# Shorter start-up for the AdaLN-FFN kernel: whole-tile first stencils on three engines in borrowed buffers, fewer input DMAs, weight folding one step earlier

A Trainium2 kernel in raw Bass, reviewed for correctness before it was run.

## The reference

~~~python
import numpy as np
import jax
import jax.numpy as jnp
def _softmax(x, axis=-1):
    return jax.nn.softmax(x, axis=axis)
def _gelu(x):
    return jax.nn.gelu(x, approximate=True)
def _silu(x):
    return jax.nn.silu(x)
def _sigmoid(x):
    return jax.nn.sigmoid(x)
def _layernorm(x, axis=-1, eps=1e-05):
    m = jnp.mean(x, axis=axis, keepdims=True)
    v = jnp.var(x, axis=axis, keepdims=True)
    return (x - m) / jnp.sqrt(v + eps)
def _scatter_add(tgt, idx, src, axis=0):
    return tgt.at[idx].add(src)
def _segment_sum(src, seg, n):
    return jax.ops.segment_sum(src, seg, n)
kernel_name = 'mk_adaln_ffn_d1_seqx_r2_a35757'
def setup_inputs(seed: int=0):
    np.random.seed(seed)
    _w = jnp.asarray
    def _rec_inputs():
        import jax
        import jax.numpy as jnp
        _rk = jax.random.key(seed)
        x = 0.5 + 0.2887 * jax.random.normal(jax.random.fold_in(_rk, 1), (8, 1024, 512), jnp.float32)
        _lenS = 1024 - jax.random.randint(jax.random.fold_in(_rk, 7), (8,), 0, max(1, 1024 // 4) + 1, jnp.int32)
        _lenS2 = 1024 - jax.random.randint(jax.random.fold_in(_rk, 8), (8,), 0, max(1, 1024 // 4) + 1, jnp.int32)
        condB_zX = jax.random.uniform(jax.random.fold_in(_rk, 11), (8,), jnp.float32, 0.0, 0.983423)
        condB_zY = jax.random.uniform(jax.random.fold_in(_rk, 12), (8,), jnp.float32, 0.0, 0.979075)
        condB_zR = jax.random.uniform(jax.random.fold_in(_rk, 13), (8,), jnp.float32, 0.0, 0.9968)
        return (x, condB_zX, condB_zY, condB_zR)
    x, condB_zX, condB_zY, condB_zR = _rec_inputs()
    def _L0_cond_setup():
        import jax, jax.numpy as jnp
        import numpy as np
        key = jax.random.key(seed)
        k1, k2, k3, k4 = jax.random.split(key, 4)
        B, H, W = (64, 512, 512)
        return {'y': jax.random.uniform(k1, (B, H, W), dtype=jnp.float32), 'zX': jax.random.uniform(k2, (B, 1), dtype=jnp.float32), 'zY': jax.random.uniform(k3, (B, 1), dtype=jnp.float32), 'zR': jax.random.uniform(k4, (B, 1), dtype=jnp.float32), 'dx': 1, 'dy': 1}
    _L0_cond_all = _L0_cond_setup()
    _L0_cond_in = {k: v for k, v in _L0_cond_all.items() if k in ()}
    del _L0_cond_all
    def _L0_ffn_setup():
        import jax, jax.numpy as jnp
        import numpy as np
        LORA_DIM = 16
        LORA_TOKEN_INDEX = 1
        B, S, D, H = (4, 1024, 512, 2048)
        key = jax.random.key(seed)
        ks = jax.random.split(key, 6)
        x = jax.random.normal(ks[0], (B, S, D), dtype=jnp.float32)
        W1 = jax.random.normal(ks[1], (H, D), dtype=jnp.float32) * 0.02
        b1 = jnp.zeros((H,), dtype=jnp.float32)
        W2 = jax.random.normal(ks[2], (D, H), dtype=jnp.float32) * 0.02
        b2 = jnp.zeros((D,), dtype=jnp.float32)
        scale = jnp.asarray(0.001, dtype=jnp.float32)
        return {'x': x, 'W1': W1, 'b1': b1, 'W2': W2, 'b2': b2, 'scale': scale}
    _L0_ffn_all = _L0_ffn_setup()
    _L0_ffn_in = {k: v for k, v in _L0_ffn_all.items() if k in ('W1', 'b1', 'W2', 'b2', 'scale')}
    del _L0_ffn_all
    return {'x': x, 'condB_zX': condB_zX, 'condB_zY': condB_zY, 'condB_zR': condB_zR, 'L0_ffn_W1': _L0_ffn_in['W1'], 'L0_ffn_b1': _L0_ffn_in['b1'], 'L0_ffn_W2': _L0_ffn_in['W2'], 'L0_ffn_b2': _L0_ffn_in['b2'], 'L0_ffn_scale': _L0_ffn_in['scale']}
def reference(x, condB_zX, condB_zY, condB_zR, L0_ffn_W1, L0_ffn_b1, L0_ffn_W2, L0_ffn_b2, L0_ffn_scale):
    import jax
    import jax.numpy as jnp
    def _L0_cond_ref(y, zX, zY, zR, dx, dy):
        import jax, jax.numpy as jnp
        import numpy as np
        yp_x = jnp.pad(y, ((0, 0), (0, 0), (1, 1)), mode='reflect')
        lap_x = (yp_x[:, :, :-2] - 2.0 * y + yp_x[:, :, 2:]) / (dx * dx)
        yp_y = jnp.pad(y, ((0, 0), (1, 1), (0, 0)), mode='reflect')
        lap_y = (yp_y[:, :-2, :] - 2.0 * y + yp_y[:, 2:, :]) / (dy * dy)
        du_dt = zX[:, :, None] * lap_x + zY[:, :, None] * lap_y + zR[:, :, None] * y * (1.0 - y)
        return du_dt
    def _L0_ffn_ref(x, W1, b1, W2, b2, scale):
        import jax, jax.numpy as jnp
        import numpy as np
        LORA_DIM = 16
        LORA_TOKEN_INDEX = 1
        B, S, D, H = (4, 1024, 512, 2048)
        Bx, Sx, Dx = x.shape
        Hx = W1.shape[0]
        lt = jax.lax.dynamic_slice_in_dim(x, LORA_TOKEN_INDEX, LORA_DIM, axis=1)
        even = lt[:, ::2, :]
        odd = lt[:, 1::2, :]
        m1 = (even[:, :4, :, None] * odd[:, :4, None, :]).reshape(Bx, Hx, Dx)
        m2 = (even[:, 4:, :, None] * odd[:, 4:, None, :]).reshape(Bx, Dx, Hx)
        h = jnp.einsum('bsd,hd->bsh', x, W1) + scale * jnp.einsum('bsd,bhd->bsh', x, m1) + b1
        h = jax.nn.gelu(h, approximate=False)
        out = jnp.einsum('bsh,oh->bso', h, W2) + scale * jnp.einsum('bsh,boh->bso', h, m2) + b2
        return out
    x = x + _L0_ffn_ref(_L0_cond_ref(x, condB_zX[:, None], condB_zY[:, None], condB_zR[:, None], 1, 1), L0_ffn_W1, L0_ffn_b1, L0_ffn_W2, L0_ffn_b2, L0_ffn_scale)
    return x
_drawn_inputs = setup_inputs
def setup_inputs(seed=0):
    import zlib
    import numpy as np
    out = dict(_drawn_inputs(seed))
    spreads = {'L0_ffn_b1': (0.0, 0.1), 'L0_ffn_b2': (0.0, 0.1)}
    factors = {'condB_zR': 3.461}
    for name, (base, spread) in spreads.items():
        noise = np.random.default_rng([zlib.crc32(name.encode()), seed]).standard_normal(out[name].shape)
        drawn = base * np.exp(spread * noise) if base else spread * noise
        out[name] = jnp.asarray(drawn.astype(out[name].dtype))
    for name, factor in factors.items():
        out[name] = (out[name] * factor).astype(out[name].dtype)
    return out
~~~

## The kernel before

This version passed the check below.

~~~python
import concourse.bass as bass
from concourse import mybir
from contextlib import ExitStack
def adaln_ffn_kernel(nc: bass.Bass, xT, x, zX, zY, zR, w1, b1, w2, b2, scale, out):
    f32 = mybir.dt.float32
    f32r = mybir.dt.float32r
    ALU = mybir.AluOpType
    ACT = mybir.ActivationFunctionType
    B, S, D = 8, 1024, 512
    NH = 2 * B
    NK = 16
    G = NH * NK
    NP = 8
    NST = 3
    DRAM_EP = nc.dram_tensor("ep_scratch", (B * 8, D), f32, kind="Internal").ap()
    def w_step(n):
        b, k = divmod(n, NK)
        return k - 2 if b == 0 else 16 * (2 * b - 1) + 2 + int(1.75 * k)
    def p_step(m):
        H, n = divmod(m, NP)
        return -1 if H == 0 else 16 * (H - 1) + 1 + int(1.7 * n)
    def sc_step(b):
        return -1 if b == 0 else 16 * (2 * b - 2) + 6
    ctx = ExitStack()
    with ctx:
        def sb(name, shape, dt=f32):
            return ctx.enter_context(nc.sbuf_tensor(name, shape, dt))
        def sem(name):
            return ctx.enter_context(nc.semaphore(name))
        Wh = sb("Wh", [128, NK, 1024], f32r)
        Wl = sb("Wl", [128, NK, 1024], f32r)
        yh = sb("yh", [128, 2, 4, 512], f32r)
        yl = sb("yl", [128, 2, 4, 512], f32r)
        gh = sb("gh", [128, 2, 512], f32r)
        gl = sb("gl", [128, 2, 512], f32r)
        stg = sb("stg", [128, NST, 1024])
        EB = sb("EB", [128, 2, 1024])
        xr = sb("xr", [128, 4, 512])
        b2t = sb("b2t", [128, 512])
        X = sb("X", [128, 2, 6, 130])
        T = sb("T", [128, 2, 4, 64])
        XS = sb("XS", [128, 6, 18])
        SC = sb("SC", [128, 2, 4, 8])
        b1t = sb("b1t", [128, NK])
        zt = sb("zt", [128, 5, B])
        zn = sb("zn", [64, 6])
        po = [ctx.enter_context(nc.psum_tensor(f"po{t}", [128, 512], f32)) for t in range(4)]
        ph = [ctx.enter_context(nc.psum_tensor(f"ph{t}", [128, 512], f32)) for t in range(4)]
        s_l1 = sem("s_l1")
        s_l2 = sem("s_l2")
        s_o = sem("s_o")
        s_ge = sem("s_ge")
        s_gh = sem("s_gh")
        s_gl = sem("s_gl")
        s_st = sem("s_st")
        s_wh = sem("s_wh")
        s_wl = sem("s_wl")
        s_af = sem("s_af")
        s_y = sem("s_y")
        s_yh = sem("s_yh")
        s_yl = sem("s_yl")
        s_ev = sem("s_ev")
        s_xb = sem("s_xb")
        s_sc = sem("s_sc")
        s_v = sem("s_v")
        s_ep = sem("s_ep")
        d_c = sem("d_c")
        d_zn = sem("d_zn")
        d_b2 = sem("d_b2")
        d_N = sem("d_N")
        d_ep = sem("d_ep")
        d_xs = sem("d_xs")
        d_st = [sem(f"d_st{i}") for i in range(NST)]
        d_eb = [sem(f"d_eb{i}") for i in range(2)]
        d_X = [sem(f"d_X{i}") for i in range(2)]
        d_xr = [sem(f"d_xr{i}") for i in range(4)]
        d_out = [sem(f"d_out{i}") for i in range(4)]
        N = xr[0:64, 0:3, :]
        nW = xr[0:64, 3, :]
        nA = EB[0:64, 1, 0:512]
        nB = EB[0:64, 1, 512:1024]
        block = ctx.enter_context(nc.Block())
        queue = []
        def at(step, fn):
            queue.append((step, len(queue), fn))
        def rows(dst, b, t0, n, s):
            def src(p0, np_, d0, nd):
                return bass.AP(xT.tensor, (b * D + d0) * S + t0, [[4 * S, np_], [S, nd], [1, n]])
            return [(dst[1:127, :, :], src(1, 126, 3, 6)),
                    (dst[0:1, 1:6, :], src(0, 1, 0, 5)), (dst[0:1, 0:1, :], src(0, 1, 1, 1)),
                    (dst[127:128, 0:5, :], src(127, 1, 507, 5)), (dst[127:128, 5:6, :], src(127, 1, 510, 1))]
        def load_X(i):
            def fn(e):
                H, tile = divmod(i, 4)
                b, t0 = H // 2, (H % 2) * 512 + 128 * tile
                if i >= 2:
                    e.wait_ge(s_y, 2 * (i - 2) + 2)
                lo = 1 if t0 == 0 else 0
                hi = 129 if t0 + 128 == S else 130
                for dst, src in rows(X[:, i % 2, :, lo:hi], b, t0 - 1 + lo, hi - lo, None):
                    e.dma_start(dst, src).then_inc(d_X[i % 2], 16)
            at(-5 if i < 2 else p_step(2 * (i - 2) + 1) + 0.7, fn)
        def load_XS(b):
            def fn(e):
                if b:
                    e.wait_ge(s_sc, b)
                for dst, src in rows(XS[:, :, :], b, 0, 18, None):
                    e.dma_start(dst, src).then_inc(d_xs, 16)
            at(-8 if b == 0 else sc_step(b - 1) + 1.5, fn)
        def load_stg(n):
            def fn(e):
                k = n % NK
                if n >= NST:
                    e.wait_ge(s_wl, n - NST + 1)
                e.dma_start(stg[:, n % NST, 0:512], w1[k]).then_inc(d_st[n % NST], 16)
                e.dma_start(stg[:, n % NST, 512:1024], w2[k]).then_inc(d_st[n % NST], 16)
            at(-6 if n < NST else w_step(n - NST) + 2, fn)
        def load_EB(v):
            def fn(e):
                b, j = divmod(v, 4)
                if v == 0:
                    e.wait_ge(d_ep, 16)
                if v >= 2:
                    e.wait_ge(s_st, 4 * (v - 2) + 4)
                r = 8 * b
                e.dma_start(EB[:, v % 2, 0:512], DRAM_EP[r + j:r + j + 1, :].broadcast_to([128, 512]))\
                 .then_inc(d_eb[v % 2], 16)
                e.dma_start(EB[:, v % 2, 512:1024].rearrange("p (i q) -> p i q", i=4),
                            bass.AP(DRAM_EP.tensor, (r + 4) * D + j * 128, [[0, 128], [D, 4], [1, 128]]))\
                 .then_inc(d_eb[v % 2], 16)
            at(-3 if v < 2 else w_step(4 * (v - 2) + 3) + 1, fn)
        def load_xr(H):
            def fn(e):
                b, t0 = H // 2, (H % 2) * 512
                for t in range(4):
                    if H == 0:
                        e.wait_ge(d_ep, 16)
                    else:
                        e.wait_ge(d_out[t], 16 * H)
                    e.dma_start(xr[:, t, :], x[b, t0 + 128 * t:t0 + 128 * (t + 1), :]).then_inc(d_xr[t], 16)
            at(2 if H == 0 else 16 * H + 4, fn)
        def store(H):
            def fn(e):
                b, t0 = H // 2, (H % 2) * 512
                for t in range(4):
                    e.wait_ge(s_ev, 4 * H + t + 1)
                    e.dma_start(out[b, t0 + 128 * t:t0 + 128 * (t + 1), :], xr[:, t, :]).then_inc(d_out[t], 16)
            at(16 * (H + 1) + 1, fn)
        def load_first(e):
            for b in range(B):
                e.dma_start(N[8 * b:8 * b + 8, :, :].rearrange("p a d -> p (a d)"),
                            bass.AP(x.tensor, b * S * D, [[2 * D, 8], [1, 3 * D]])).then_inc(d_N, 16)
            for i, z in enumerate((zX, zY, zR)):
                e.dma_start(zn[:, i:i + 1], bass.AP(z.tensor, 0, [[1, 8], [0, 8], [1, 1]])).then_inc(d_zn, 16)
            e.dma_start(zn[:, 5:6], bass.AP(scale.tensor, 0, [[0, 64], [1, 1]])).then_inc(d_zn, 16)
            for i, z in enumerate((zX, zY, zR)):
                e.dma_start(zt[:, i, :], bass.AP(z.tensor, 0, [[0, 128], [1, 8]])).then_inc(d_c, 16)
            e.dma_start(b1t[:, :].rearrange("p (j c) -> p j c", j=4),
                        b1.rearrange("(j p c) -> p j c", j=4, c=4)).then_inc(d_c, 16)
            e.dma_start(b2t[:, :], bass.AP(b2.tensor, 0, [[0, 128], [1, 512]])).then_inc(d_b2, 16)
        at(-10, load_first)
        def store_ep(e):
            e.wait_ge(s_ep, 1)
            e.dma_start(DRAM_EP[:, :], N[:, 0, :]).then_inc(d_ep, 16)
        at(-4, store_ep)
        for i in range(4 * NH):
            load_X(i)
        for b in range(B):
            load_XS(b)
        for n in range(B * NK):
            load_stg(n)
        for v in range(4 * B):
            load_EB(v)
        for H in range(NH):
            load_xr(H)
            store(H)
        queue.sort(key=lambda q: q[:2])
        @block.sync
        def _(e):
            for _, _, fn in queue:
                fn(e)
            for t in range(4):
                e.wait_ge(d_out[t], 16 * NH)
        w_at, w_after, p_at, p_after, sc_at = {}, {}, {}, {}, {}
        for n in range(B * NK):
            if w_step(n) >= 0:
                w_at.setdefault(w_step(n), []).append(n)
            w_after.setdefault(max(w_step(n) + 1, 0), []).append(n)
        for m in range(NP, NP * NH):
            p_at.setdefault(p_step(m), []).append(m)
            p_after.setdefault(p_step(m) + 1, []).append(m)
        for b in range(1, B):
            sc_at.setdefault(sc_step(b), []).append(b)
        last = G + 1
        @block.gpsimd
        def _(e):
            e.wait_ge(d_b2, 16)
            for H in range(NH):
                for t in range(4):
                    e.wait_ge(d_xr[t], 16 * (H + 1))
                    e.tensor_tensor(xr[:, t, :], xr[:, t, :], b2t[:, :], ALU.add).then_inc(s_xb, 1)
        @block.tensor
        def _(e):
            def l1(g):
                H, k = divmod(g, NK)
                b, h = divmod(H, 2)
                if k == 0:
                    e.wait_ge(s_yl, NP * (H + 1))
                if h == 0:
                    e.wait_ge(s_wl, NK * b + k + 1)
                if g >= 4:
                    e.wait_ge(s_gl, g - 3)
                for c in range(4):
                    wc = slice(128 * c, 128 * c + 128)
                    e.matmul(ph[g % 4][:, :], Wh[:, k, wc], yh[:, h, c, :], start=(c == 0), stop=False)
                    e.matmul(ph[g % 4][:, :], Wh[:, k, wc], yl[:, h, c, :], start=False, stop=False)
                    mm = e.matmul(ph[g % 4][:, :], Wl[:, k, wc], yh[:, h, c, :], start=False, stop=(c == 3))
                mm.then_inc(s_l1, 1)
            def l2(g):
                H, k = divmod(g, NK)
                e.wait_ge(s_gl, g + 1)
                for t in range(4):
                    if k == 0 and H > 0:
                        e.wait_ge(s_ev, 4 * (H - 1) + t + 1)
                    st = slice(128 * t, 128 * t + 128)
                    e.matmul(po[t][:, :], gh[:, g % 2, st], Wh[:, k, 512:1024], start=(k == 0), stop=False)
                    e.matmul(po[t][:, :], gh[:, g % 2, st], Wl[:, k, 512:1024], start=False, stop=False)
                    mm = e.matmul(po[t][:, :], gl[:, g % 2, st], Wh[:, k, 512:1024], start=False, stop=(k == NK - 1))
                    if k == NK - 1:
                        mm.then_inc(s_o, 1)
                        if t == 3:
                            mm = None
                if mm is not None:
                    mm.then_inc(s_l2, 1)
            for g in range(G + 1):
                if g < G:
                    l1(g)
                if g > 0:
                    l2(g - 1)
        def l2_done(e, g):
            H, k = divmod(g, NK)
            if k == NK - 1:
                e.wait_ge(s_o, 4 * (H + 1))
            else:
                e.wait_ge(s_l2, (NK - 1) * H + k + 1)
        @block.scalar
        def _(e):
            def affine(m):
                H, n = divmod(m, NP)
                tile = 4 * H + n // 2
                e.wait_ge(d_X[tile % 2], 80 * (tile // 2 + 1))
                if m:
                    e.wait_ge(s_yl, m)
                o = 1 + 64 * (n % 2)
                e.activation(T[:, 0, :, :], X[:, tile % 2, 1:5, o:o + 64], ACT.Identity,
                             bias=zt[:, 4, H // 2:H // 2 + 1], scale=zt[:, 3, H // 2:H // 2 + 1]).then_inc(s_af, 1)
            def yhi(m):
                H, n = divmod(m, NP)
                e.wait_ge(s_y, m + 1)
                if n == 0 and H >= 2:
                    e.wait_ge(s_l1, NK * (H - 1))
                e.activation(yh[:, H % 2, :, 64 * n:64 * n + 64], T[:, 0, :, :], ACT.Copy).then_inc(s_yh, 1)
            def whi(n):
                b, k = divmod(n, NK)
                e.wait_ge(s_st, n + 1)
                if b:
                    l2_done(e, NK * (2 * b - 1) + k)
                e.activation(Wh[:, k, :], stg[:, n % NST, :], ACT.Copy).then_inc(s_wh, 1)
            e.wait_ge(d_c, 64)
            e.wait_ge(s_v, 4)
            for m in range(NP):
                affine(m)
                if m == 0:
                    whi(0)
                yhi(m)
            for g in range(last):
                if g < G:
                    e.wait_ge(s_l1, g + 1)
                    e.activation(ph[g % 4][:, :], ph[g % 4][:, :], ACT.Gelu,
                                 bias=b1t[:, g % NK:g % NK + 1]).then_inc(s_ge, 1)
                    e.wait_ge(s_ge, g + 1)
                    if g >= 2:
                        l2_done(e, g - 2)
                    e.activation(gh[:, g % 2, :], ph[g % 4][:, :], ACT.Copy).then_inc(s_gh, 1)
                for n in w_after.get(g, []):
                    if n:
                        whi(n)
                for m in p_after.get(g, []):
                    yhi(m)
                for m in p_at.get(g, []):
                    affine(m)
        @block.vector
        def _(e):
            links = [0]
            def link(ins):
                links[0] += 1
                ins.then_inc(s_v, 1)
            def linked():
                e.wait_ge(s_v, links[0])
            def fold(n):
                b, k = divmod(n, NK)
                j, c = divmod(k, 4)
                v = 4 * b + j
                e.wait_ge(d_st[n % NST], 32 * (n // NST + 1))
                if c == 0:
                    e.wait_ge(d_eb[v % 2], 32 * (v // 2 + 1))
                if k == 0:
                    e.wait_ge(s_sc, b + 1)
                for cd in range(4):
                    sl = slice(128 * cd, 128 * cd + 128)
                    e.scalar_tensor_tensor(stg[:, n % NST, sl], EB[:, v % 2, 128 * c:128 * c + 128],
                                           SC[:, b % 2, cd, j:j + 1], stg[:, n % NST, sl], ALU.mult, ALU.add)
                for i in range(4):
                    sl = slice(512 + 128 * i, 640 + 128 * i)
                    op = e.scalar_tensor_tensor(stg[:, n % NST, sl], EB[:, v % 2, sl],
                                                SC[:, b % 2, c, 4 + i:5 + i], stg[:, n % NST, sl], ALU.mult, ALU.add)
                op.then_inc(s_st, 1)
            def wlo(n):
                e.wait_ge(s_wh, n + 1)
                k = n % NK
                e.tensor_tensor(Wl[:, k, :], stg[:, n % NST, :], Wh[:, k, :].bitcast(f32), ALU.subtract)\
                 .then_inc(s_wl, 1)
            def piece(m):
                H, n = divmod(m, NP)
                b, h = divmod(H, 2)
                tile = 4 * H + n // 2
                x_ = X[:, tile % 2, :, :]
                e.wait_ge(d_X[tile % 2], 80 * (tile // 2 + 1))
                if h == 0 and n == 0:
                    link(e.tensor_copy(x_[:, :, 0:1], x_[:, :, 2:3]))
                if h == 1 and n == 6:
                    link(e.tensor_copy(x_[:, :, 129:130], x_[:, :, 127:128]))
                o = 1 + 64 * (n % 2)
                if m:
                    e.wait_ge(s_y, m)
                link(e.tensor_tensor(T[:, 1, :, :], x_[:, 0:4, o:o + 64], x_[:, 2:6, o:o + 64], ALU.add))
                e.wait_ge(s_af, m + 1)
                link(e.tensor_tensor(T[:, 0, :, :], T[:, 0, :, :], x_[:, 1:5, o:o + 64], ALU.mult))
                linked()
                link(e.scalar_tensor_tensor(T[:, 0, :, :], T[:, 1, :, :], zt[:, 0, b:b + 1], T[:, 0, :, :],
                                            ALU.mult, ALU.add))
                linked()
                link(e.tensor_tensor(T[:, 1, :, :], x_[:, 1:5, o - 1:o + 63], x_[:, 1:5, o + 1:o + 65], ALU.add))
                linked()
                e.scalar_tensor_tensor(T[:, 0, :, :], T[:, 1, :, :], zt[:, 1, b:b + 1], T[:, 0, :, :],
                                       ALU.mult, ALU.add).then_inc(s_y, 1)
            def ylo(m):
                H, n = divmod(m, NP)
                e.wait_ge(s_yh, m + 1)
                sl = slice(64 * n, 64 * n + 64)
                e.tensor_tensor(yl[:, H % 2, :, sl], T[:, 0, :, :], yh[:, H % 2, :, sl].bitcast(f32), ALU.subtract)\
                 .then_inc(s_yl, 1)
            def scalars(b):
                e.wait_ge(d_xs, 80 * (b + 1))
                if b >= 2:
                    e.wait_ge(s_st, NK * (b - 1))
                cen = XS[:, 1:5, 2:17:2]
                o = SC[:, b % 2, :, :]
                tb = T[:, 1, :, 0:8]
                link(e.tensor_scalar(o, cen, zt[:, 3, b:b + 1], zt[:, 4, b:b + 1], ALU.mult, ALU.add))
                link(e.tensor_tensor(tb, XS[:, 0:4, 2:17:2], XS[:, 2:6, 2:17:2], ALU.add))
                linked()
                link(e.tensor_tensor(o, o, cen, ALU.mult))
                linked()
                link(e.scalar_tensor_tensor(o, tb, zt[:, 0, b:b + 1], o, ALU.mult, ALU.add))
                linked()
                link(e.tensor_tensor(tb, XS[:, 1:5, 1:16:2], XS[:, 1:5, 3:18:2], ALU.add))
                linked()
                e.scalar_tensor_tensor(o, tb, zt[:, 1, b:b + 1], o, ALU.mult, ALU.add).then_inc(s_sc, 1)
                e.wait_ge(s_sc, b + 1)
            def glo(g):
                e.wait_ge(s_gh, g + 1)
                e.tensor_tensor(gl[:, g % 2, :], ph[g % 4][:, :], gh[:, g % 2, :].bitcast(f32), ALU.subtract)\
                 .then_inc(s_gl, 1)
            def evac(H):
                for t in range(4):
                    e.wait_ge(s_o, 4 * H + t + 1)
                    e.wait_ge(s_xb, 4 * H + t + 1)
                    e.tensor_tensor(xr[:, t, :], po[t][:, :], xr[:, t, :], ALU.add).then_inc(s_ev, 1)
            def coefficients(z, w):
                link(e.tensor_scalar(z[3], z[2], -1.0, None, ALU.mult))
                link(e.tensor_tensor(z[4], z[0], z[1], ALU.add))
                linked()
                link(e.tensor_scalar(z[4], z[4], -2.0, None, ALU.mult))
                linked()
                link(e.tensor_tensor(z[4], z[4], z[2], ALU.add))
                linked()
            e.wait_ge(d_c, 64)
            coefficients([zt[:, i, :] for i in range(5)], B)
            e.wait_ge(d_zn, 64)
            coefficients([zn[:, i:i + 1] for i in range(5)], 1)
            e.wait_ge(d_N, 16 * B)
            link(e.tensor_tensor(nA, N[:, 0, :], N[:, 2, :], ALU.add))
            link(e.tensor_tensor(nB[:, 1:511], N[:, 1, 0:510], N[:, 1, 2:512], ALU.add))
            link(e.tensor_scalar(nB[:, 0:1], N[:, 1, 1:2], 2.0, None, ALU.mult))
            link(e.tensor_scalar(nB[:, 511:512], N[:, 1, 510:511], 2.0, None, ALU.mult))
            link(e.tensor_scalar(nW, N[:, 1, :], zn[:, 3:4], zn[:, 4:5], ALU.mult, ALU.add))
            linked()
            link(e.tensor_tensor(nW, nW, N[:, 1, :], ALU.mult))
            linked()
            link(e.scalar_tensor_tensor(nW, nB, zn[:, 0:1], nW, ALU.mult, ALU.add))
            linked()
            link(e.scalar_tensor_tensor(nW, nA, zn[:, 1:2], nW, ALU.mult, ALU.add))
            linked()
            e.tensor_scalar(N[:, 0, :].rearrange("p (c q) -> p c q", c=4),
                            nW.rearrange("p (q c) -> p c q", c=4), zn[:, 5:6], None, ALU.mult).then_inc(s_ep, 1)
            scalars(0)
            piece(0)
            fold(0)
            ylo(0)
            wlo(0)
            for m in range(1, NP):
                piece(m)
                ylo(m)
            fold(1)
            for g in range(last):
                if g < G:
                    glo(g)
                if g % NK == 0 and g > 0:
                    evac(g // NK - 1)
                for n in w_after.get(g, []):
                    if n:
                        wlo(n)
                for m in p_after.get(g, []):
                    ylo(m)
                for b in sc_at.get(g, []):
                    scalars(b)
                for n in w_at.get(g, []):
                    fold(n)
                for m in p_at.get(g, []):
                    piece(m)
_INS = ["xT", "x", "zX", "zY", "zR", "w1", "b1", "w2", "b2", "scale"]
def kernel(x, condB_zX, condB_zY, condB_zR, L0_ffn_W1, L0_ffn_b1, L0_ffn_W2, L0_ffn_b2, L0_ffn_scale):
    import numpy as _np
    import concourse.bacc as _bacc
    from concourse import mybir as _mybir
    from concourse.bass_utils import run_bass_kernel_spmd as _run
    x = _np.asarray(x)
    w1 = _np.asarray(L0_ffn_W1).reshape(4, 128, 4, 128, 4).transpose(0, 2, 3, 4, 1).reshape(16, 128, 512)
    w2 = _np.asarray(L0_ffn_W2).reshape(512, 4, 128, 4).transpose(1, 3, 2, 0).reshape(16, 128, 512)
    data = {
        "xT": x.transpose(0, 2, 1), "x": x, "zX": condB_zX, "zY": condB_zY, "zR": condB_zR,
        "w1": w1, "b1": L0_ffn_b1, "w2": w2, "b2": L0_ffn_b2, "scale": _np.asarray(L0_ffn_scale).reshape(1),
    }
    nc = _bacc.Bacc("TRN2", target_bir_lowering=False, num_devices=1)
    arrays, args = {}, []
    for name in _INS:
        a = _np.ascontiguousarray(data[name])
        arrays[f"in_{name}_dram"] = a
        args.append(nc.dram_tensor(f"in_{name}_dram", a.shape, _mybir.dt.from_np(a.dtype), kind="ExternalInput").ap())
    args.append(nc.dram_tensor("out_0_dram", (8, 1024, 512), _mybir.dt.float32, kind="ExternalOutput").ap())
    adaln_ffn_kernel(nc, *args)
    r = _run(nc, [arrays], core_ids=[0])
    return r.results[0]["out_0_dram"]
~~~

## The change

The change shortens the prologue before the first matmul. The three condition vectors arrive as one packed tensor, and each stencil tile takes three DMAs instead of five. The first four stencil tiles are computed 128 columns at a time by ScalarE, GpSimd and VectorE together, using `T`, `b2t`, `stg` and `xr` as scratch before those buffers take their normal contents. Weight folding for the first batch starts one step earlier, a dummy Gelu warms the activation table, and the first weight and `b1` loads move to the scalar queue.

~~~diff
--- before.py
+++ after.py
@@ -1,8 +1,8 @@
 import concourse.bass as bass
 from concourse import mybir
 from contextlib import ExitStack
-def adaln_ffn_kernel(nc: bass.Bass, xT, x, zX, zY, zR, w1, b1, w2, b2, scale, out):
+def adaln_ffn_kernel(nc: bass.Bass, xT, x, z, w1, b1, w2, b2, scale, out):
     f32 = mybir.dt.float32
     f32r = mybir.dt.float32r
     ALU = mybir.AluOpType
     ACT = mybir.ActivationFunctionType
@@ -14,9 +14,9 @@
     NST = 3
     DRAM_EP = nc.dram_tensor("ep_scratch", (B * 8, D), f32, kind="Internal").ap()
     def w_step(n):
         b, k = divmod(n, NK)
-        return k - 2 if b == 0 else 16 * (2 * b - 1) + 2 + int(1.75 * k)
+        return k - 3 if b == 0 else 16 * (2 * b - 1) + 2 + int(1.75 * k)
     def p_step(m):
         H, n = divmod(m, NP)
         return -1 if H == 0 else 16 * (H - 1) + 1 + int(1.7 * n)
     def sc_step(b):
@@ -41,9 +41,12 @@
         T = sb("T", [128, 2, 4, 64])
         XS = sb("XS", [128, 6, 18])
         SC = sb("SC", [128, 2, 4, 8])
         b1t = sb("b1t", [128, NK])
-        zt = sb("zt", [128, 5, B])
+        scr = sb("scr", [128, 4, 8])
+        junk = sb("junk", [128, 1])
+        zt = sb("zt", [128, B, 3])
+        zc = sb("zc", [128, 2, B])
         zn = sb("zn", [64, 6])
         po = [ctx.enter_context(nc.psum_tensor(f"po{t}", [128, 512], f32)) for t in range(4)]
         ph = [ctx.enter_context(nc.psum_tensor(f"ph{t}", [128, 512], f32)) for t in range(4)]
         s_l1 = sem("s_l1")
@@ -63,8 +66,12 @@
         s_xb = sem("s_xb")
         s_sc = sem("s_sc")
         s_v = sem("s_v")
         s_ep = sem("s_ep")
+        s_na = sem("s_na")
+        s_nw = sem("s_nw")
+        s_ab = sem("s_ab")
+        d_b1 = sem("d_b1")
         d_c = sem("d_c")
         d_zn = sem("d_zn")
         d_b2 = sem("d_b2")
         d_N = sem("d_N")
@@ -78,44 +85,55 @@
         N = xr[0:64, 0:3, :]
         nW = xr[0:64, 3, :]
         nA = EB[0:64, 1, 0:512]
         nB = EB[0:64, 1, 512:1024]
+        def first_tile(i):
+            t4 = lambda a: a.rearrange("p (c s) -> p c s", c=4)
+            if i in (0, 2):
+                t = (T[:, :, :, :].rearrange("p a c s -> p (a c s)"), stg[:, 2, 0:512], stg[:, 2, 512:1024])
+            elif i == 1:
+                t = (b2t[:, :], stg[:, 1, 0:512], stg[:, 1, 512:1024])
+            else:
+                t = (xr[:, 0, :], xr[:, 1, :], xr[:, 2, :])
+            return X[:, i % 2, :, :], [t4(a) for a in t]
         block = ctx.enter_context(nc.Block())
         queue = []
         def at(step, fn):
             queue.append((step, len(queue), fn))
-        def rows(dst, b, t0, n, s):
-            def src(p0, np_, d0, nd):
-                return bass.AP(xT.tensor, (b * D + d0) * S + t0, [[4 * S, np_], [S, nd], [1, n]])
-            return [(dst[1:127, :, :], src(1, 126, 3, 6)),
-                    (dst[0:1, 1:6, :], src(0, 1, 0, 5)), (dst[0:1, 0:1, :], src(0, 1, 1, 1)),
-                    (dst[127:128, 0:5, :], src(127, 1, 507, 5)), (dst[127:128, 5:6, :], src(127, 1, 510, 1))]
+        def rows(dst, b, t0, n):
+            def src(d0, *dims):
+                return bass.AP(xT.tensor, (b * D + d0) * S + t0, [*dims, [1, n]])
+            return [(dst[:, 1:5, :], src(0, [4 * S, 128], [S, 4])),
+                    (dst[1:127, 0:6:5, :], src(3, [4 * S, 126], [5 * S, 2])),
+                    (dst[0:128:127, 0:6:5, :], src(1, [506 * S, 2], [3 * S, 2]))]
         def load_X(i):
             def fn(e):
                 H, tile = divmod(i, 4)
                 b, t0 = H // 2, (H % 2) * 512 + 128 * tile
                 if i >= 2:
                     e.wait_ge(s_y, 2 * (i - 2) + 2)
                 lo = 1 if t0 == 0 else 0
                 hi = 129 if t0 + 128 == S else 130
-                for dst, src in rows(X[:, i % 2, :, lo:hi], b, t0 - 1 + lo, hi - lo, None):
+                for dst, src in rows(X[:, i % 2, :, lo:hi], b, t0 - 1 + lo, hi - lo):
                     e.dma_start(dst, src).then_inc(d_X[i % 2], 16)
-            at(-5 if i < 2 else p_step(2 * (i - 2) + 1) + 0.7, fn)
+            at([-9, -8.5, -6, -5][i] if i < 4 else max(p_step(2 * (i - 2) + 1) + 0.7, 1), fn)
         def load_XS(b):
             def fn(e):
-                if b:
+                if b > 1:
                     e.wait_ge(s_sc, b)
-                for dst, src in rows(XS[:, :, :], b, 0, 18, None):
+                for dst, src in rows(XS[:, :, :], b, 0, 18):
                     e.dma_start(dst, src).then_inc(d_xs, 16)
-            at(-8 if b == 0 else sc_step(b - 1) + 1.5, fn)
+            at(1.5 if b == 1 else sc_step(b - 1) + 1.5, fn)
         def load_stg(n):
             def fn(e):
                 k = n % NK
                 if n >= NST:
                     e.wait_ge(s_wl, n - NST + 1)
+                elif n:
+                    e.wait_ge(s_y, 2 * n + 2 if n == 2 else 4)
                 e.dma_start(stg[:, n % NST, 0:512], w1[k]).then_inc(d_st[n % NST], 16)
                 e.dma_start(stg[:, n % NST, 512:1024], w2[k]).then_inc(d_st[n % NST], 16)
-            at(-6 if n < NST else w_step(n - NST) + 2, fn)
+            at([None, -5.5, -4.5][n] if n < NST else w_step(n - NST) + 2, fn)
         def load_EB(v):
             def fn(e):
                 b, j = divmod(v, 4)
                 if v == 0:
@@ -127,15 +145,15 @@
                  .then_inc(d_eb[v % 2], 16)
                 e.dma_start(EB[:, v % 2, 512:1024].rearrange("p (i q) -> p i q", i=4),
                             bass.AP(DRAM_EP.tensor, (r + 4) * D + j * 128, [[0, 128], [D, 4], [1, 128]]))\
                  .then_inc(d_eb[v % 2], 16)
-            at(-3 if v < 2 else w_step(4 * (v - 2) + 3) + 1, fn)
+            at(-7 if v < 2 else w_step(4 * (v - 2) + 3) + 1, fn)
         def load_xr(H):
             def fn(e):
                 b, t0 = H // 2, (H % 2) * 512
                 for t in range(4):
                     if H == 0:
-                        e.wait_ge(d_ep, 16)
+                        e.wait_ge(s_y, 8)
                     else:
                         e.wait_ge(d_out[t], 16 * H)
                     e.dma_start(xr[:, t, :], x[b, t0 + 128 * t:t0 + 128 * (t + 1), :]).then_inc(d_xr[t], 16)
             at(2 if H == 0 else 16 * H + 4, fn)
@@ -146,29 +164,26 @@
                     e.wait_ge(s_ev, 4 * H + t + 1)
                     e.dma_start(out[b, t0 + 128 * t:t0 + 128 * (t + 1), :], xr[:, t, :]).then_inc(d_out[t], 16)
             at(16 * (H + 1) + 1, fn)
         def load_first(e):
-            for b in range(B):
-                e.dma_start(N[8 * b:8 * b + 8, :, :].rearrange("p a d -> p (a d)"),
-                            bass.AP(x.tensor, b * S * D, [[2 * D, 8], [1, 3 * D]])).then_inc(d_N, 16)
-            for i, z in enumerate((zX, zY, zR)):
-                e.dma_start(zn[:, i:i + 1], bass.AP(z.tensor, 0, [[1, 8], [0, 8], [1, 1]])).then_inc(d_zn, 16)
+            e.dma_start(zt[:, :, :].rearrange("p b i -> p (b i)"), bass.AP(z.tensor, 0, [[0, 128], [1, 24]])).then_inc(d_c, 16)
+            e.dma_start(N, bass.AP(x.tensor, 0, [[S * D, 8], [2 * D, 8], [D, 3], [1, D]])).then_inc(d_N, 16)
+            e.dma_start(zn[:, 0:3], bass.AP(z.tensor, 0, [[3, 8], [0, 8], [1, 3]])).then_inc(d_zn, 16)
             e.dma_start(zn[:, 5:6], bass.AP(scale.tensor, 0, [[0, 64], [1, 1]])).then_inc(d_zn, 16)
-            for i, z in enumerate((zX, zY, zR)):
-                e.dma_start(zt[:, i, :], bass.AP(z.tensor, 0, [[0, 128], [1, 8]])).then_inc(d_c, 16)
-            e.dma_start(b1t[:, :].rearrange("p (j c) -> p j c", j=4),
-                        b1.rearrange("(j p c) -> p j c", j=4, c=4)).then_inc(d_c, 16)
+        at(-10, load_first)
+        def load_b2(e):
+            e.wait_ge(s_y, 4)
             e.dma_start(b2t[:, :], bass.AP(b2.tensor, 0, [[0, 128], [1, 512]])).then_inc(d_b2, 16)
-        at(-10, load_first)
+        at(-3.5, load_b2)
         def store_ep(e):
             e.wait_ge(s_ep, 1)
             e.dma_start(DRAM_EP[:, :], N[:, 0, :]).then_inc(d_ep, 16)
-        at(-4, store_ep)
+        at(-8, store_ep)
         for i in range(4 * NH):
             load_X(i)
-        for b in range(B):
+        for b in range(1, B):
             load_XS(b)
-        for n in range(B * NK):
+        for n in range(1, B * NK):
             load_stg(n)
         for v in range(4 * B):
             load_EB(v)
         for H in range(NH):
@@ -193,8 +208,22 @@
             sc_at.setdefault(sc_step(b), []).append(b)
         last = G + 1
         @block.gpsimd
         def _(e):
+            e.wait_ge(d_N, 16)
+            e.tensor_tensor(nA, N[:, 0, :], N[:, 2, :], ALU.add).then_inc(s_na, 1)
+            for i in range(4):
+                x_, (_, tb, ta) = first_tile(i)
+                e.wait_ge(d_X[i % 2], 48 * (i // 2 + 1))
+                if i == 2:
+                    e.wait_ge(s_y, 2)
+                if i == 3:
+                    e.wait_ge(d_ep, 16)
+                if i == 0:
+                    e.tensor_copy(x_[:, :, 0:1], x_[:, :, 2:3]).then_inc(s_ab, 1)
+                    e.wait_ge(s_ab, 1)
+                e.tensor_tensor(tb, x_[:, 0:4, 1:129], x_[:, 2:6, 1:129], ALU.add).then_inc(s_ab, 1)
+                e.tensor_tensor(ta, x_[:, 1:5, 0:128], x_[:, 1:5, 2:130], ALU.add).then_inc(s_ab, 1)
             e.wait_ge(d_b2, 16)
             for H in range(NH):
                 for t in range(4):
                     e.wait_ge(d_xr[t], 16 * (H + 1))
@@ -247,14 +276,14 @@
         def _(e):
             def affine(m):
                 H, n = divmod(m, NP)
                 tile = 4 * H + n // 2
-                e.wait_ge(d_X[tile % 2], 80 * (tile // 2 + 1))
+                e.wait_ge(d_X[tile % 2], 48 * (tile // 2 + 1))
                 if m:
                     e.wait_ge(s_yl, m)
                 o = 1 + 64 * (n % 2)
                 e.activation(T[:, 0, :, :], X[:, tile % 2, 1:5, o:o + 64], ACT.Identity,
-                             bias=zt[:, 4, H // 2:H // 2 + 1], scale=zt[:, 3, H // 2:H // 2 + 1]).then_inc(s_af, 1)
+                             bias=zc[:, 1, H // 2:H // 2 + 1], scale=zc[:, 0, H // 2:H // 2 + 1]).then_inc(s_af, 1)
             def yhi(m):
                 H, n = divmod(m, NP)
                 e.wait_ge(s_y, m + 1)
                 if n == 0 and H >= 2:
@@ -265,15 +294,37 @@
                 e.wait_ge(s_st, n + 1)
                 if b:
                     l2_done(e, NK * (2 * b - 1) + k)
                 e.activation(Wh[:, k, :], stg[:, n % NST, :], ACT.Copy).then_inc(s_wh, 1)
-            e.wait_ge(d_c, 64)
-            e.wait_ge(s_v, 4)
-            for m in range(NP):
-                affine(m)
-                if m == 0:
+            e.dma_start(stg[:, 0, 0:512], w1[0]).then_inc(d_st[0], 16)
+            e.dma_start(stg[:, 0, 512:1024], w2[0]).then_inc(d_st[0], 16)
+            e.dma_start(b1t[:, :].rearrange("p (j c) -> p j c", j=4),
+                        b1.rearrange("(j p c) -> p j c", j=4, c=4)).then_inc(d_b1, 16)
+            e.wait_ge(d_c, 16)
+            e.activation(junk[:, :], zt[:, 0, 0:1], ACT.Gelu)
+            e.wait_ge(d_N, 16)
+            e.wait_ge(s_v, 8)
+            e.activation(nW, N[:, 1, :], ACT.Identity, bias=zn[:, 4:5], scale=zn[:, 3:4]).then_inc(s_nw, 1)
+            def first_affine(i):
+                x_, (t0, _, _) = first_tile(i)
+                e.wait_ge(d_X[i % 2], 48 * (i // 2 + 1))
+                if i == 2:
+                    e.wait_ge(s_yl, 2)
+                if i == 3:
+                    e.wait_ge(d_ep, 16)
+                e.activation(t0, x_[:, 1:5, 1:129], ACT.Identity,
+                             bias=zc[:, 1, 0:1], scale=zc[:, 0, 0:1]).then_inc(s_af, 2)
+            first_affine(0)
+            first_affine(1)
+            for i in range(4):
+                e.wait_ge(s_y, 2 * i + 2)
+                e.activation(yh[:, 0, :, 128 * i:128 * i + 128], first_tile(i)[1][0], ACT.Copy).then_inc(s_yh, 2)
+                if i < 2:
+                    first_affine(i + 2)
+                if i == 2:
                     whi(0)
-                yhi(m)
+            whi(1)
+            e.wait_ge(d_b1, 16)
             for g in range(last):
                 if g < G:
                     e.wait_ge(s_l1, g + 1)
                     e.activation(ph[g % 4][:, :], ph[g % 4][:, :], ACT.Gelu,
@@ -282,9 +333,9 @@
                     if g >= 2:
                         l2_done(e, g - 2)
                     e.activation(gh[:, g % 2, :], ph[g % 4][:, :], ACT.Copy).then_inc(s_gh, 1)
                 for n in w_after.get(g, []):
-                    if n:
+                    if n > 1:
                         whi(n)
                 for m in p_after.get(g, []):
                     yhi(m)
                 for m in p_at.get(g, []):
@@ -324,9 +375,9 @@
                 H, n = divmod(m, NP)
                 b, h = divmod(H, 2)
                 tile = 4 * H + n // 2
                 x_ = X[:, tile % 2, :, :]
-                e.wait_ge(d_X[tile % 2], 80 * (tile // 2 + 1))
+                e.wait_ge(d_X[tile % 2], 48 * (tile // 2 + 1))
                 if h == 0 and n == 0:
                     link(e.tensor_copy(x_[:, :, 0:1], x_[:, :, 2:3]))
                 if h == 1 and n == 6:
                     link(e.tensor_copy(x_[:, :, 129:130], x_[:, :, 127:128]))
@@ -336,38 +387,40 @@
                 link(e.tensor_tensor(T[:, 1, :, :], x_[:, 0:4, o:o + 64], x_[:, 2:6, o:o + 64], ALU.add))
                 e.wait_ge(s_af, m + 1)
                 link(e.tensor_tensor(T[:, 0, :, :], T[:, 0, :, :], x_[:, 1:5, o:o + 64], ALU.mult))
                 linked()
-                link(e.scalar_tensor_tensor(T[:, 0, :, :], T[:, 1, :, :], zt[:, 0, b:b + 1], T[:, 0, :, :],
+                link(e.scalar_tensor_tensor(T[:, 0, :, :], T[:, 1, :, :], zt[:, b, 0:0 + 1], T[:, 0, :, :],
                                             ALU.mult, ALU.add))
                 linked()
                 link(e.tensor_tensor(T[:, 1, :, :], x_[:, 1:5, o - 1:o + 63], x_[:, 1:5, o + 1:o + 65], ALU.add))
                 linked()
-                e.scalar_tensor_tensor(T[:, 0, :, :], T[:, 1, :, :], zt[:, 1, b:b + 1], T[:, 0, :, :],
+                e.scalar_tensor_tensor(T[:, 0, :, :], T[:, 1, :, :], zt[:, b, 1:1 + 1], T[:, 0, :, :],
                                        ALU.mult, ALU.add).then_inc(s_y, 1)
             def ylo(m):
                 H, n = divmod(m, NP)
                 e.wait_ge(s_yh, m + 1)
                 sl = slice(64 * n, 64 * n + 64)
                 e.tensor_tensor(yl[:, H % 2, :, sl], T[:, 0, :, :], yh[:, H % 2, :, sl].bitcast(f32), ALU.subtract)\
                  .then_inc(s_yl, 1)
             def scalars(b):
-                e.wait_ge(d_xs, 80 * (b + 1))
+                if b:
+                    e.wait_ge(d_xs, 48 * b)
                 if b >= 2:
                     e.wait_ge(s_st, NK * (b - 1))
-                cen = XS[:, 1:5, 2:17:2]
+                x_ = XS[:, :, :] if b else X[:, 0, :, 1:19]
+                cen = x_[:, 1:5, 2:17:2]
                 o = SC[:, b % 2, :, :]
-                tb = T[:, 1, :, 0:8]
-                link(e.tensor_scalar(o, cen, zt[:, 3, b:b + 1], zt[:, 4, b:b + 1], ALU.mult, ALU.add))
-                link(e.tensor_tensor(tb, XS[:, 0:4, 2:17:2], XS[:, 2:6, 2:17:2], ALU.add))
+                tb = scr[:, :, :]
+                link(e.tensor_scalar(o, cen, zc[:, 0, b:b + 1], zc[:, 1, b:b + 1], ALU.mult, ALU.add))
+                link(e.tensor_tensor(tb, x_[:, 0:4, 2:17:2], x_[:, 2:6, 2:17:2], ALU.add))
                 linked()
                 link(e.tensor_tensor(o, o, cen, ALU.mult))
                 linked()
-                link(e.scalar_tensor_tensor(o, tb, zt[:, 0, b:b + 1], o, ALU.mult, ALU.add))
-                linked()
-                link(e.tensor_tensor(tb, XS[:, 1:5, 1:16:2], XS[:, 1:5, 3:18:2], ALU.add))
-                linked()
-                e.scalar_tensor_tensor(o, tb, zt[:, 1, b:b + 1], o, ALU.mult, ALU.add).then_inc(s_sc, 1)
+                link(e.scalar_tensor_tensor(o, tb, zt[:, b, 0:0 + 1], o, ALU.mult, ALU.add))
+                linked()
+                link(e.tensor_tensor(tb, x_[:, 1:5, 1:16:2], x_[:, 1:5, 3:18:2], ALU.add))
+                linked()
+                e.scalar_tensor_tensor(o, tb, zt[:, b, 1:1 + 1], o, ALU.mult, ALU.add).then_inc(s_sc, 1)
                 e.wait_ge(s_sc, b + 1)
             def glo(g):
                 e.wait_ge(s_gh, g + 1)
                 e.tensor_tensor(gl[:, g % 2, :], ph[g % 4][:, :], gh[:, g % 2, :].bitcast(f32), ALU.subtract)\
@@ -376,51 +429,71 @@
                 for t in range(4):
                     e.wait_ge(s_o, 4 * H + t + 1)
                     e.wait_ge(s_xb, 4 * H + t + 1)
                     e.tensor_tensor(xr[:, t, :], po[t][:, :], xr[:, t, :], ALU.add).then_inc(s_ev, 1)
-            def coefficients(z, w):
+            def coefficients(z):
                 link(e.tensor_scalar(z[3], z[2], -1.0, None, ALU.mult))
                 link(e.tensor_tensor(z[4], z[0], z[1], ALU.add))
                 linked()
                 link(e.tensor_scalar(z[4], z[4], -2.0, None, ALU.mult))
                 linked()
                 link(e.tensor_tensor(z[4], z[4], z[2], ALU.add))
                 linked()
-            e.wait_ge(d_c, 64)
-            coefficients([zt[:, i, :] for i in range(5)], B)
-            e.wait_ge(d_zn, 64)
-            coefficients([zn[:, i:i + 1] for i in range(5)], 1)
-            e.wait_ge(d_N, 16 * B)
-            link(e.tensor_tensor(nA, N[:, 0, :], N[:, 2, :], ALU.add))
+            e.wait_ge(d_c, 16)
+            coefficients([zt[:, :, 0], zt[:, :, 1], zt[:, :, 2], zc[:, 0, :], zc[:, 1, :]])
+            e.wait_ge(d_zn, 32)
+            coefficients([zn[:, i:i + 1] for i in range(5)])
+            e.wait_ge(d_N, 16)
             link(e.tensor_tensor(nB[:, 1:511], N[:, 1, 0:510], N[:, 1, 2:512], ALU.add))
             link(e.tensor_scalar(nB[:, 0:1], N[:, 1, 1:2], 2.0, None, ALU.mult))
             link(e.tensor_scalar(nB[:, 511:512], N[:, 1, 510:511], 2.0, None, ALU.mult))
-            link(e.tensor_scalar(nW, N[:, 1, :], zn[:, 3:4], zn[:, 4:5], ALU.mult, ALU.add))
-            linked()
+            e.wait_ge(s_nw, 1)
             link(e.tensor_tensor(nW, nW, N[:, 1, :], ALU.mult))
             linked()
             link(e.scalar_tensor_tensor(nW, nB, zn[:, 0:1], nW, ALU.mult, ALU.add))
             linked()
+            e.wait_ge(s_na, 1)
             link(e.scalar_tensor_tensor(nW, nA, zn[:, 1:2], nW, ALU.mult, ALU.add))
             linked()
             e.tensor_scalar(N[:, 0, :].rearrange("p (c q) -> p c q", c=4),
                             nW.rearrange("p (q c) -> p c q", c=4), zn[:, 5:6], None, ALU.mult).then_inc(s_ep, 1)
+            def first_stencil(i):
+                x_, (t0, tb, ta) = first_tile(i)
+                e.wait_ge(s_af, 2 * i + 2)
+                link(e.tensor_tensor(t0, t0, x_[:, 1:5, 1:129], ALU.mult))
+                linked()
+                e.wait_ge(s_ab, 2 * i + 2)
+                link(e.scalar_tensor_tensor(t0, tb, zt[:, 0, 0:1], t0, ALU.mult, ALU.add))
+                linked()
+                e.wait_ge(s_ab, 2 * i + 3)
+                e.scalar_tensor_tensor(t0, ta, zt[:, 0, 1:2], t0, ALU.mult, ALU.add).then_inc(s_y, 2)
+            def first_lo(i):
+                sl = slice(128 * i, 128 * i + 128)
+                e.wait_ge(s_yh, 2 * i + 2)
+                e.tensor_tensor(yl[:, 0, :, sl], first_tile(i)[1][0], yh[:, 0, :, sl].bitcast(f32),
+                                ALU.subtract).then_inc(s_yl, 2)
+            e.wait_ge(d_X[0], 48)
             scalars(0)
-            piece(0)
+            first_stencil(0)
+            first_stencil(1)
+            first_lo(0)
+            first_stencil(2)
+            first_lo(1)
             fold(0)
-            ylo(0)
+            first_stencil(3)
+            first_lo(2)
             wlo(0)
-            for m in range(1, NP):
-                piece(m)
-                ylo(m)
+            first_lo(3)
             fold(1)
+            fold(2)
+            wlo(1)
             for g in range(last):
                 if g < G:
                     glo(g)
                 if g % NK == 0 and g > 0:
                     evac(g // NK - 1)
                 for n in w_after.get(g, []):
-                    if n:
+                    if n > 1:
                         wlo(n)
                 for m in p_after.get(g, []):
                     ylo(m)
                 for b in sc_at.get(g, []):
@@ -428,9 +501,9 @@
                 for n in w_at.get(g, []):
                     fold(n)
                 for m in p_at.get(g, []):
                     piece(m)
-_INS = ["xT", "x", "zX", "zY", "zR", "w1", "b1", "w2", "b2", "scale"]
+_INS = ["xT", "x", "z", "w1", "b1", "w2", "b2", "scale"]
 def kernel(x, condB_zX, condB_zY, condB_zR, L0_ffn_W1, L0_ffn_b1, L0_ffn_W2, L0_ffn_b2, L0_ffn_scale):
     import numpy as _np
     import concourse.bacc as _bacc
     from concourse import mybir as _mybir
@@ -438,9 +511,9 @@
     x = _np.asarray(x)
     w1 = _np.asarray(L0_ffn_W1).reshape(4, 128, 4, 128, 4).transpose(0, 2, 3, 4, 1).reshape(16, 128, 512)
     w2 = _np.asarray(L0_ffn_W2).reshape(512, 4, 128, 4).transpose(1, 3, 2, 0).reshape(16, 128, 512)
     data = {
-        "xT": x.transpose(0, 2, 1), "x": x, "zX": condB_zX, "zY": condB_zY, "zR": condB_zR,
+        "xT": x.transpose(0, 2, 1), "x": x, "z": _np.stack([condB_zX, condB_zY, condB_zR], axis=1),
         "w1": w1, "b1": L0_ffn_b1, "w2": w2, "b2": L0_ffn_b2, "scale": _np.asarray(L0_ffn_scale).reshape(1),
     }
     nc = _bacc.Bacc("TRN2", target_bir_lowering=False, num_devices=1)
     arrays, args = {}, []
~~~

## The check

The check is the build for the chip, then a run in the instruction-level simulator with its race detector on. The run must end, and the outputs must be finite and agree with the reference within bounds. The ways it can end:

A. it passes
B. a data race: two accesses to the same memory (SBUF, PSUM or DRAM) that nothing orders, a PSUM bank conflict among them
C. a semaphore race: a wait that different increments can meet, or an increment or clear that is not ordered with a wait and can change what the wait sees
D. deadlock or hang: instructions wait on each other for ever, whether the build finds the cycle, the simulator stops, or the run times out
E. NaN or inf turns up in an output or on the way
F. wrong values: finite, but they differ from the reference by more than the check allows
G. a read of memory that was never written or still holds another tile's data, or an access out of bounds
H. the build refuses the kernel: no space, an operand or instruction that the hardware rules do not allow, or a check of the builder such as low-precision accumulation
I. the chip stops the program with an error

## The review, before the run

**Borrowed buffers (highest risk).** `first_tile` lends out buffers that later DMAs fill, so each DMA must wait for the last reader. For the neighbour sums `tb` and `ta`, the last reader is `first_stencil`, which increments `s_y`. For the result `t0`, the last readers come later: ScalarE's `yh` copy (`s_yh`) and VectorE's `first_lo` (`s_yl`).

- `stg[:, 1]` holds tile 1's `tb`/`ta`. `load_stg(1)` waits `s_y >= 4`. Safe.
- `stg[:, 2]` serves tiles 0 and 2. GpSimd waits `s_y >= 2` before tile 2, and `load_stg(2)` waits 6. Safe.
- `T` is `t0` for tiles 0 and 2. `first_affine(2)` waits `s_yl >= 2`, and `affine(8)` waits `s_yl >= 8`. Safe.
- `xr[:, 0]` is `t0` for tile 3. `load_xr(0)` names only `s_y >= 8`. However, `load_stg(4)` sits earlier on the sync queue and waits `s_wl >= 2`. `wlo(1)` follows `first_lo(3)` on VectorE, and `first_lo(3)` waited `s_yh >= 8`. Safe by transitivity.
- `b2t` is `t0` for tile 1. `load_b2` does `e.wait_ge(s_y, 4)` and then overwrites it. At `s_y = 4` the stencil is written, but neither the `yh` copy for `i = 1` nor `first_lo(1)` is covered.

**Looking for a hidden order on `b2t`.** The sync queue near that point is -5.5 `load_stg(1)` (`s_y >= 4`), -5 `load_X(3)` (4), -4.5 `load_stg(2)` (6), -3.5 `load_b2` (4). The strongest knowledge available is `s_y >= 6`, the end of `first_stencil(2)`.

VectorE's order is `first_stencil(2)`, then `first_lo(1)`, so `s_y = 6` precedes that read of `b2t`. `first_stencil(2)` needs only `s_af >= 6` from ScalarE. That comes from `first_affine(2)`, which is issued before the `i = 1` copy. Both readers are therefore unordered with the DMA write. DMA latency probably lets the reads win in practice, but no semaphore says so. A wait on `s_yl >= 4` would cover both readers.

**Setup region.** `nA` (GpSimd, `s_na`), `nW` (ScalarE, `s_nw`) and `nB` (VectorE, `linked()`) are all waited for. `N[:, 0]` is rewritten after `s_na`. `EB[:, 1]` is reloaded after `d_ep`. Tile 3 waits `d_ep` before writing `xr`. Safe.

**Counts.**
- Two `coefficients` calls make 8 links, matching `s_v >= 8`.
- `s_ab` reaches 2i+2 and 2i+3 because tile 0 adds one copy.
- `d_X` counts 48 per load and `d_xs` counts 48·b.
- `s_af`, `s_y`, `s_yh` and `s_yl` all end the prologue at 8.
- Each `d_X` reload follows all readers of its slot through `s_y`.

**Deadlock.** Scalar `whi(0)` needs `fold(0)`, which comes before `first_stencil(3)`. `first_affine(3)` is issued before `yh` 2. With `k - 3`, folds 0–2 and `wlo` 0–1 run in the prologue, and the `n > 1` filters match on both engines. `load_stg(5)` needs `wlo(2)` at g = 0, which is reachable. No cycle found.

**Indices.** The `rows` sources give d = 1 and 4 at partition 0, and 507 and 510 at partition 127, so the reflection is right. `X[:, 0, :, 1:19]` matches the old `XS` window. The packed `zt`/`zc` indexing agrees with the old coefficients.

**Build.** SBUF totals about 212,100 bytes per partition. The Trainium skill's "SBUF — State Buffer" page gives about 208 KiB (212,992) usable, so it fits narrowly. The partition-stepped slice `0:128:127` and the four-dimensional `N` source are new forms. The old `zn` load already paired a 64-row destination with an 8×8 source.

**Numerics.** The stencil arithmetic, high/low split and matmul order are unchanged.

Least trust: `load_b2` against tile 1's use of `b2t`.

A 6%, B 85%, C 1%, D 2%, E 0.5%, F 1.5%, G 0.5%, H 3%, I 0.5%

Forecast: B

## The result

The version failed with a data race.

~~~text
RaceCondition: Single-core race (core 0)
WRITE(b2t) without proper synchronization with prior op READ(b2t) which is DVE instruction #32, but this WRITE is only synchronized with DVE instructions through #31. The current op is SDMA packets on HWDGE queue of SP (qSPDynamicHW) engines 0,1,2,3,4,5,6,7,8,9,10,11,12,13,14,15 (#25 on engine 0).
Prior Instruction I-10443 : DVE TensorTensor out=[dt.float32r@yl_set+128:[[4096, 128], [512, 4], [1, 128]]] in=[dt.float32@b2t_set:[[512, 128], [1, 512]], dt.float32@yh_set+128:[[4096, 128], [512, 4], [1, 128]]] op=AluOpType.subtract  update:S[s_yl]+=2
Current Instruction I-84 :  SP DMACopy wait:S[s_y]>=4 out=[dt.float32@b2t_set:[[512, 128], [1, 512]]] in=[dt.float32@in_b2_dram_set:[[0, 128], [1, 512]]] queue=qSPDynamicHW mode=Copy oob_is_err=True cce_op=AluOpType.bypass single_packet=False ant_dge_precooked=True  update:S[d_b2]+=16
~~~

## The repair

A later version passed the same check. Against the failing version:

~~~diff
--- before.py
+++ after.py
@@ -129,7 +129,7 @@
                 if n >= NST:
                     e.wait_ge(s_wl, n - NST + 1)
                 elif n:
-                    e.wait_ge(s_y, 2 * n + 2 if n == 2 else 4)
+                    e.wait_ge(s_y, 2 * n + 2)
                 e.dma_start(stg[:, n % NST, 0:512], w1[k]).then_inc(d_st[n % NST], 16)
                 e.dma_start(stg[:, n % NST, 512:1024], w2[k]).then_inc(d_st[n % NST], 16)
             at([None, -5.5, -4.5][n] if n < NST else w_step(n - NST) + 2, fn)
@@ -152,7 +152,7 @@
                 b, t0 = H // 2, (H % 2) * 512
                 for t in range(4):
                     if H == 0:
-                        e.wait_ge(s_y, 8)
+                        e.wait_ge(s_yl, 8)
                     else:
                         e.wait_ge(d_out[t], 16 * H)
                     e.dma_start(xr[:, t, :], x[b, t0 + 128 * t:t0 + 128 * (t + 1), :]).then_inc(d_xr[t], 16)
@@ -171,7 +171,7 @@
             e.dma_start(zn[:, 5:6], bass.AP(scale.tensor, 0, [[0, 64], [1, 1]])).then_inc(d_zn, 16)
         at(-10, load_first)
         def load_b2(e):
-            e.wait_ge(s_y, 4)
+            e.wait_ge(s_yl, 4)
             e.dma_start(b2t[:, :], bass.AP(b2.tensor, 0, [[0, 128], [1, 512]])).then_inc(d_b2, 16)
         at(-3.5, load_b2)
         def store_ep(e):
@@ -388,12 +388,12 @@
                 e.wait_ge(s_af, m + 1)
                 link(e.tensor_tensor(T[:, 0, :, :], T[:, 0, :, :], x_[:, 1:5, o:o + 64], ALU.mult))
                 linked()
-                link(e.scalar_tensor_tensor(T[:, 0, :, :], T[:, 1, :, :], zt[:, b, 0:0 + 1], T[:, 0, :, :],
+                link(e.scalar_tensor_tensor(T[:, 0, :, :], T[:, 1, :, :], zt[:, b, 0:1], T[:, 0, :, :],
                                             ALU.mult, ALU.add))
                 linked()
                 link(e.tensor_tensor(T[:, 1, :, :], x_[:, 1:5, o - 1:o + 63], x_[:, 1:5, o + 1:o + 65], ALU.add))
                 linked()
-                e.scalar_tensor_tensor(T[:, 0, :, :], T[:, 1, :, :], zt[:, b, 1:1 + 1], T[:, 0, :, :],
+                e.scalar_tensor_tensor(T[:, 0, :, :], T[:, 1, :, :], zt[:, b, 1:2], T[:, 0, :, :],
                                        ALU.mult, ALU.add).then_inc(s_y, 1)
             def ylo(m):
                 H, n = divmod(m, NP)
@@ -415,11 +415,11 @@
                 linked()
                 link(e.tensor_tensor(o, o, cen, ALU.mult))
                 linked()
-                link(e.scalar_tensor_tensor(o, tb, zt[:, b, 0:0 + 1], o, ALU.mult, ALU.add))
+                link(e.scalar_tensor_tensor(o, tb, zt[:, b, 0:1], o, ALU.mult, ALU.add))
                 linked()
                 link(e.tensor_tensor(tb, x_[:, 1:5, 1:16:2], x_[:, 1:5, 3:18:2], ALU.add))
                 linked()
-                e.scalar_tensor_tensor(o, tb, zt[:, b, 1:1 + 1], o, ALU.mult, ALU.add).then_inc(s_sc, 1)
+                e.scalar_tensor_tensor(o, tb, zt[:, b, 1:2], o, ALU.mult, ALU.add).then_inc(s_sc, 1)
                 e.wait_ge(s_sc, b + 1)
             def glo(g):
                 e.wait_ge(s_gh, g + 1)
~~~

## Which parts matter

Each of these was run through the same check:

- only the part of the repair at lines 132 to 132 (from `e.wait_ge(s_y, 2 * n + 2 if n == 2 else 4)`) of the failing version: failed with a data race, as before
- only the part of the repair at lines 155 to 155 (from `e.wait_ge(s_y, 8)`) of the failing version: failed with a data race, as before
- only the part of the repair at lines 174 to 174 (from `e.wait_ge(s_y, 4)`) of the failing version: passed the check
- only the part of the repair at lines 391 to 391 (from `link(e.scalar_tensor_tensor(T[:, 0, :, :], T[:, 1, :, :], zt[:, b, 0:0`) of the failing version: failed with a data race, as before
- only the part of the repair at lines 396 to 396 (from `e.scalar_tensor_tensor(T[:, 0, :, :], T[:, 1, :, :], zt[:, b, 1:1 + 1]`) of the failing version: failed with a data race, as before
- only the part of the repair at lines 418 to 422 (from `link(e.scalar_tensor_tensor(o, tb, zt[:, b, 0:0 + 1], o, ALU.mult, ALU`) of the failing version: failed with a data race, as before

## Why

The fault is the wait in `load_b2`. The function holds `e.wait_ge(s_y, 4)` and then starts the DMA that fills `b2t`.

In the new prologue `b2t` is lent out first. For `i == 1`, `first_tile` returns `b2t[:, :]` as `t0`, the buffer in which tile 1's stencil result is built. `s_y` counts finished stencils, two per tile, so `s_y >= 4` says that tile 1's result has been written. It does not say that the result has been read.

Two readers come afterwards:
- ScalarE's `i = 1` copy into `yh`, which increments `s_yh`.
- VectorE's `first_lo(1)`, which subtracts `yh` from `b2t` and increments `s_yl`.

The tool's numbers follow from counting VectorE's instructions from one, leaving the waits out:
- two `coefficients` calls: 1 to 8
- three `nB` operations: 9 to 11
- four more for `nW` and `N`: 12 to 15
- `scalars(0)`: 16 to 21
- `first_stencil(0)`: 22 to 24
- `first_stencil(1)`: 25 to 27
- `first_lo(0)`: 28
- `first_stencil(2)`: 29 to 31
- `first_lo(1)`: 32

The DMA's own wait covers VectorE only through number 27. Earlier on the sync queue, `load_stg(2)` (step -4.5) waited `s_y >= 6`, which is the end of `first_stencil(2)`, number 31. That matches "only synchronized with DVE instructions through #31".

Number 32 is the next VectorE instruction. The message shows it reading `b2t_set` and writing `yl_set+128`, the columns of tile 1, with `update:S[s_yl]+=2`. On VectorE, one more instruction of ordering was needed.

The part runs decide the repair. Changing only line 174 to `e.wait_ge(s_yl, 4)` passed. `s_yl` is raised by two per `first_lo`, in order on one engine, so 4 means `first_lo(1)` has completed. `first_lo(1)` itself waited `s_yh >= 4`, so the new wait also covers ScalarE's copy. This is a cure: both readers are now ordered before the overwrite.

The other parts each failed as before, and the code shows why:
- Line 132 writes the same numbers another way: `2 * n + 2` is 4 for n = 1 and 6 for n = 2.
- Lines 391, 396 and 418 to 422 respell `0:0 + 1` as `0:1` and `1:1 + 1` as `1:2`.
- Line 155 states directly an order for `xr` that already held. `load_stg(4)` (step 0) precedes `load_xr(0)` (step 2) on the sync queue and waits `s_wl >= 2`. `wlo(1)` supplies that after `first_lo(3)`. The line-174 run passed with `s_y >= 8` still in `load_xr(0)`.

The evidence leaves two things open. The message names only the VectorE read; that ScalarE's copy was unordered too follows from the code but was not reported. Nothing shows whether the DMA would actually land before either read.

## On a chip

It could: if the DMA landed first, tile 1's `yh` or `yl` would be formed from broadcast `b2` values, giving wrong outputs that nothing in the kernel would report. The Trainium skill's page "Trainium Architecture — The Big Picture" calls unsynchronised access to the same memory by independent engines a real hazard; that the wait leaves these accesses unordered rests on the code. How often the DMA would win was not measured, and its start-up latency may let the reads go first.

## The review in hindsight

The forecast was right, in letter and in place. The deciding step was to separate, for each borrowed buffer, the last reader of the neighbour sums from the last readers of `t0`. That showed that `s_y` proves a write of `b2t` and not its reads.

The review then credited the sync queue with its strongest earlier wait: "The strongest knowledge available is `s_y >= 6`, the end of `first_stencil(2)`." It noted that `first_lo(1)` follows immediately. This is the boundary the tool printed as 31 against 32. The proposed wait on `s_yl >= 4` is the repair that passed alone.

Calling `xr[:, 0]` safe by transitivity was also borne out, since the version with `s_y >= 8` left in `load_xr(0)` passed. No real flaw shows in the steps that the runs test.

## What to carry to other kernels

When a buffer is lent to an earlier phase, list every later reader of the borrowed contents and check that the refilling DMA is ordered after each of them, on every engine; a semaphore that marks the result as written does not by itself cover its consumers. Before calling a wait too weak or strong enough, add what earlier waits on the same queue already prove, and follow which instruction each count stands for. Here that sum separated one borrowed buffer that was ordered only indirectly (`xr[:, 0]`) from one that was a single VectorE instruction short (`b2t`).
